# AdaLN block: chunked causal linear attention and top-2 mixture-of-experts feed-forward

A Trainium2 kernel in raw Bass, and a series of changes to it. Each change is traced through the code, then its result is given.

The kernel walks 64 tiles of 128 tokens, in groups of four, through layer norm, projections, chunked linear attention, a second layer norm and top-2 expert routing; the expert feed-forward then works on the routed rows. Each engine has its own program inside one `nc.Block`: `run_slots` calls an engine's `slot_` for each tile index, and semaphores are the only order between engines. PE writes scores and attention outputs into the four banks of `SCW` and state updates into `PM`. DVE masks the scores into `Sm`, keeps the running state in the four slots of `Sbd`, and does the routing arithmetic counted by `route`. ACT moves PSUM results to SBUF and applies exponentials and scalings, while SP and Pool handle data movement and smaller steps.

## The inputs

The reference program's inputs, by name, type and shape:

~~~text
L0_attn_x: float32 [4, 2048, 256]
L0_attn_w_qkv: float32 [768, 256]
L0_attn_w_out: float32 [256, 256]
L0_ffn_w_router: float32 [8, 256]
L0_ffn_w_gate: float32 [512, 256]
L0_ffn_w_down: float32 [8, 256, 512]
L0_c: float32 [4, 256]
L0_wmod: float32 [256, 1536]
~~~

## The kernel

This version passes the check below. Parts that the changes do not touch are left out, as marked.

~~~python
from contextlib import ExitStack
import concourse.bass as bass
from concourse import mybir
F32 = mybir.dt.float32
BF16 = mybir.dt.bfloat16
F32R = mybir.dt.float32r
I32 = mybir.dt.int32
ALU = mybir.AluOpType
ACT = mybir.ActivationFunctionType
AX_X = mybir.AxisListType.X
P = 128
D = 256
DC = D // P
H = 16
DH = D // H
HC = H // DC
VW = 32
CH = P // 2
SW = DH + 1
SPLIT = ((0, 0), (0, 1), (1, 0))
BATCH = 4
SEQ = 2048
TOK = BATCH * SEQ
TILES = TOK // P
GT = 4
GROUPS = TILES // GT
GW = GT * P
TPB = SEQ // P
GPB = TPB // GT
E = 8
F = 512
FC = F // P
CAP = 1280
SLOTS = E * CAP
ROW = D + 4 + D
BW = 256
BS = CAP // BW
EARLY = 8
PLACED = 6
BIG = 1.0e5
LN_EPS = 1e-5
DEN_EPS = 1e-6
NR = 28
def adaln_block(nc, x, wqkv, wo, wr, wg, wd, c, wmod, out, xe, mod_rows):
    with ExitStack() as ctx:
        def sb(name, shape, dt=F32):
            return ctx.enter_context(nc.sbuf_tensor(name, shape, dt))
        def ps(name):
            return ctx.enter_context(nc.psum_tensor(name, [P, 512], F32))
        def sem(name):
            return ctx.enter_context(nc.semaphore(name))
        X = sb("X", [P, TILES, D])
        QT = sb("QT", [P, 2, DC, GW])
        QM = sb("QM", [P, 2, 2, DC, P])
        KT = sb("KT", [P, 2, DC, GW])
        VA = sb("VA", [P, 2, GT, H, SW])
# ... lines 57 to 61 left out
        EX = sb("EX", [P, 2, GW])
# ... lines 63 to 66 left out
        AK = sb("AK", [P, 2 * D])
# ... lines 68 to 78 left out
        MB = sb("MB", [P, BATCH, 4, D])
# ... lines 80 to 128 left out
        with ExitStack() as attention:
            Sm = attention.enter_context(nc.sbuf_tensor("Sm", [P, 2, H, P], F32))
        QS = sb("QS", [P, 2, FC, BW], F32R)
        KS = sb("KS", [P, 2, DC, BW], F32R)
        VS = sb("VS", [P, 2, DC, BW], F32R)
        w_d_lo = sb("w_d_lo", [P, FC, D], F32R)
        Smf = Sm[:].rearrange("p a h i -> p (a h i)")
        def Smh(tp):
            return Sm[:, tp].rearrange("p h i -> p (h i)")[:, 0:H * CH].rearrange("p (r m i) -> p r m i", r=4, i=CH)
        w_ogs = [w_og[:], Smf[:, H * CH:H * CH + DC * D].rearrange("p (c n) -> p c n", c=DC)]
# ... lines 139 to 155 left out
        WD = [[wq_flat[:, k * 1024:(k + 1) * 1024].rearrange("p (f n) -> p f n", f=FC) for k in range(2)],
# ... lines 157 to 159 left out
        XT = [a.rearrange("p (k c n) -> p k c n", k=2, c=DC)
# ... lines 161 to 164 left out
        PJ0 = ps("PJ0")
        PM = ctx.enter_context(nc.psum_tensor("PM", [P, 2, 512], F32))
        PJ, MD = [PJ0[:], PM[:, 0, :]], PM[:, 1, :]
        SCW = ctx.enter_context(nc.psum_tensor("SCW", [P, 4, 512], F32))
        SC = [SCW[:, k, :] for k in range(2)]
        KR, MA = SCW[:, 2, :], SCW[:, 3, :]
        OB = SCW[:, :, 2 * P:2 * P + DC * CH].rearrange("p (b k) (c i) -> p k b c i", k=2, c=DC)
        SB = ps("SB")
        lg_ps = PJ[1][:, P:2 * P].rearrange("p (t w) -> p t w", t=GT)
        pos_sb = SB[:, 2 * P:2 * P + GT * E].rearrange("p (t e) -> p t e", t=GT)
        pos_pj = PJ[1][:, 0:GT * E].rearrange("p (t e) -> p t e", t=GT)
        last_lg = KR[:, 0:GT * 32].rearrange("p (t w) -> p t w", t=GT)
        last_pos = KR[:, 256:256 + GT * E].rearrange("p (t e) -> p t e", t=GT)
        def pos_of(g):
            return last_pos if g == GROUPS - 1 else pos_pj if g == GROUPS - 2 else pos_sb
# ... lines 180 to 206 left out
        w_hi = sem("w_hi")
        w_lo = sem("w_lo")
        h_raw = sem("h_raw")
        h_hi = sem("h_hi")
        h_lo = sem("h_lo")
        q_masked = sem("q_masked")
        scores_run = sem("scores_run")
        sc_full = sem("sc_full")
        sm_done = sem("sm_done")
        ak_full = sem("ak_full")
        ak_done = sem("ak_done")
        state_full = sem("state_full")
        state_read = sem("state_read")
# ... lines 220 to 272 left out
        N_CONST = 13
        block = ctx.enter_context(nc.Block())
        def at_least(eng, s, n):
            if not (isinstance(n, int) and n <= 0):
                eng.wait_ge(s, n)
        def run_slots(slot, early=None):
            for n in range(-8, TILES + 10):
                slot(n // 8, n % 8, n)
                if early and n < 8:
                    early(n + 8)
        def tile_ok(n):
            return 0 <= n < TILES
        def routing(n):
# ... lines 286 to 288 left out
            return n // 4 - 2, ("columns", "first", "second", "place")[n % 4]
        def group_ok(n):
            return 0 <= n < GROUPS
        def head(cc, r, s):
            return cc * HC + 2 * r + s
        def lgt_of(g):
            return (PJ[1] if g == GROUPS - 2 else MD)[:, 0:P]
        def part(k):
            return slice(CH * k, CH * k + CH)
        @block.sync
        def _(sp):
# ... lines 300 to 315 left out
            sp.dma_start(MB[:].rearrange("p b k d -> p b (k d)"),
                         mod_rows.unsqueeze(0).to_broadcast([P, BATCH, 4 * D])).then_inc(mb_in, 16)
            for g in range(4, EARLY):
                load_rows_of(g)
            def leave(g):
# ... lines 321 to 324 left out
                if g % GPB < 2:
                    at_least(sp, sent[k], g // 2 * 128)
                    sp.dma_start(Hrow[:, k, :, D + 4:ROW],
                                 MB[:, g // GPB, 3, :].unsqueeze(1).to_broadcast([P, GT, D])).then_inc(gb_in[k], 16)
            sp.wait_ge(w_lo, 1)
            sp.wait_ge(mb_in, 32)
# ... lines 331 to 346 left out
            def load_rows(ep, s, n):
                S = ep * (2 * BS) + s
# ... lines 349 to 362 left out
        def _(pool):
# ... lines 364 to 395 left out
            def breather(k):
                pool.tensor_tensor(idle[:, k:k + 1], mhalf[:, 0:1], mhalf[:, 0:1], ALU.add).then_inc(breath, 1)
            def slot_(it, j, n):
                T = it * 8 + j
                G = it * 2 + j // 4
# ... lines 401 to 449 left out
                def last_deviations(t0, t1, part):
                    ts = slice(t0, t1)
                    pool.wait_ge(vpe2, GROUPS - 1 + part)
                    pool.tensor_tensor(rs2[:, ts], vp2[:, ts], mhalf[:, ts], ALU.pow).then_inc(pow2, 1)
                    pool.wait_ge(pow2, GROUPS - 1 + part)
                    pool.tensor_tensor(nb2[:, ts], nm2[:, ts], rs2[:, ts], ALU.mult).then_inc(rstd2, 1)
# ... lines 456 to 534 left out
            def give_back(ep, s, n):
                S = ep * (2 * BS) + s
# ... lines 537 to 560 left out
        def _(act):
# ... lines 562 to 582 left out
            def stage1_transposed(G, cidx):
                N = G + 1
                act.wait_ge(pj_full, 8 * N + cidx + 1)
                at_least(act, h_lo, 2 * (N - 1) + cidx + 1)
                b = N // 4
                act.activation(hT_raw[:, cidx, :], PJ[1 - cidx][:], ACT.Identity, scale=saca[:, DC + cidx, b:b + 1],
                               bias=saca[:, cidx, b:b + 1]).then_inc(h_raw, 1)
            def stage1_hi(G, cidx):
                N = G + 1
                act.wait_ge(h_raw, 2 * N + cidx + 1)
                act.activation(hT[:, 0, cidx, :], hT_raw[:, cidx, :], ACT.Copy).then_inc(h_hi, 1)
            def stage1_qk(G, m, npar, n_next):
                N = G + 1
# ... lines 596 to 616 left out
            def columns_scaled(cidx, cols, full):
                act.wait_ge(h2t_full, full)
                act.wait_ge(col2_done, 1)
                act.activation(h2T[:, cidx, cols], PJ[cidx][:, cols], ACT.Identity,
                               scale=saca2[:, DC + cidx:DC + cidx + 1],
                               bias=saca2[:, cidx:cidx + 1]).then_inc(h2t_done, 1)
            def rows_kept(g, half):
                late = g - GROUPS + 2
                act.wait_ge(sent[g % 2], 128 * (GROUPS // 2 - 1))
                act.wait_ge(back_full, 2 * late + half + 1)
                act.activation(Hrow[:, g % 2, 2 * half:2 * half + 2, 0:D],
                               PJ[half * late][:].rearrange("p (t d) -> p t d", t=2), ACT.Copy).then_inc(rows_out, 1)
            def weights(g):
                act.wait_ge(route, NR * g + 8)
                act.activation(ee[:], lp[:], ACT.Exp).then_inc(gexp, 1)
                act.activation(e12[:, 1, :], m2[:], ACT.Exp).then_inc(gexp, 1)
                if g >= 2:
                    act.wait_ge(sent[g % 2], 128 * (g // 2))
                act.activation(Hrow[:, g % 2, :, D + 3:D + 4], rk[:, 0, :].unsqueeze(2), ACT.Copy,
                               scale=-1.0, bias=float(E)).then_inc(gexp, 1)
            def last_group():
                columns_and_keys(TILES)
                for t in range(GT - 1):
                    last_norm(t)
                act.wait_ge(lgt_full, GROUPS - 1)
                act.wait_ge(back_full, 2)
                for cidx in range(DC):
                    columns_scaled(cidx, slice(0, 3 * P), 2 * (GROUPS - 1) + cidx + 1)
                last_norm(3)
                for cidx in range(DC):
                    columns_scaled(cidx, slice(3 * P, 4 * P), 2 * GROUPS + cidx + 1)
                for half in range(2):
                    rows_kept(GROUPS - 1, half)
                weights(GROUPS - 1)
            def ln1_norm(G, gl):
                L = G + 2
# ... lines 653 to 657 left out
            def logits_kept(g):
                act.wait_ge(lgt_full, g + 1)
                act.activation(lgT[:], lgt_of(g), ACT.Copy).then_inc(lgt_done, 1)
# ... lines 661 to 663 left out
            def next_tile_queries(n):
                q1, g1 = (n + 1) % 4, (n + 1) // 4
                act.wait_ge(phi_done, 4 * g1 + 4)
                if n >= 1:
                    act.wait_ge(sc_full, n)
                for odd in range(2):
                    act.activation(QM[:, (n + 1) % 2, odd], QT[:, g1 % 2, :, q1 * P:(q1 + 1) * P], ACT.Copy,
                                   scale=parity[:, odd:odd + 1]).then_inc(q_masked, 1)
            def columns_and_keys(n):
                c0, c1 = (0 if tile_ok(n - 1) else D), (2 * D if tile_ok(n + 1) else D)
                act.wait_ge(ak_full, n + 2)
                at_least(act, op_full, n - 1)
                at_least(act, state_full, n + 1 if tile_ok(n) else n)
                act.activation(AK[:, c0:c1], MD[:, c0:c1], ACT.Copy).then_inc(ak_done, 1)
            def stage1_v(G, u, npar, n_next):
                N = G + 1
# ... lines 680 to 685 left out
            def slot_(it, j, n):
                T, G = n, n // 4
# ... lines 688 to 725 left out
                    next_tile_queries(n)
                if tile_ok(n):
                    act.wait_ge(av_done, T + 1)
                    at_least(act, on_full, T)
                    act.activation(OTs[:].rearrange("p b c k i -> p k b c i"), OB, ACT.Copy
                                   ).then_inc(ot_done, 1)
                if stage1 and q == 0:
                    stage1_transposed(G, 0)
                if routed and step == "columns":
                    logits_kept(g)
                if stage1 and q == 0:
                    stage1_hi(G, 0)
                    stage1_transposed(G, 1)
                    stage1_hi(G, 1)
                if tile_ok(n) and tile_ok(n + 1) and q != 0:
                    next_tile_queries(n)
                if group_ok(gn - 1) and q == 1:
                    ln2_norm(G, gn)
# ... lines 744 to 758 left out
            def hidden(ep, s, n):
                S = ep * (2 * BS) + s
# ... lines 761 to 770 left out
            def slots_hi(ep, s, n):
                S = ep * (2 * BS) + s
# ... lines 773 to 802 left out
        def _(dve):
            dve.memset(VA[:], 1.0).then_inc(dve_setup, 1)
            dve.wait_ge(ones_set, 1)
            def early(j):
                if j == 2:
                    dve.wait_ge(consts, N_CONST)
                    dve.tensor_reduce(parity[:, 0:1], pairmask[:], AX_X, ALU.add).then_inc(gate_fix, 1)
                    dve.wait_ge(gate_fix, 1)
                    dve.tensor_scalar(parity[:, 1:2], parity[:, 0:1], -1.0, 1.0, ALU.mult, ALU.add).then_inc(dve_setup, 1)
                    dve.wait_ge(dve_setup, 2)
                    for cc in range(DC):
                        dve.tensor_copy(headmask[:, 2 * cc:2 * cc + 2, :],
                                        parity[:].unsqueeze(2).to_broadcast([P, 2, SW])).then_inc(dve_setup, 1)
                    dve.scalar_tensor_tensor(tri64[:], tri[:, 0:CH], tri[:, CH - 1:CH], tri[:, CH:P], ALU.subtract,
                                             ALU.add).then_inc(dve_setup, 1)
                    dve.wait_ge(wq_in, 16)
                    dve.wait_ge(rstd1, 1)
                    dve.tensor_copy(w_qkv[:, 0], w_qkv_raw).then_inc(w_hi, 1)
                    dve.wait_ge(w_hi, 1)
                    dve.tensor_tensor(w_qkv[:, 1], w_qkv_raw, w_qkv[:, 0].bitcast(F32), ALU.subtract).then_inc(w_lo, 1)
                if j == 4:
                    for cidx in range(DC):
                        dve.wait_ge(h_hi, cidx + 1)
                        dve.tensor_tensor(hT[:, 1, cidx, :], hT_raw[:, cidx, :], hT[:, 0, cidx, :].bitcast(F32),
                                          ALU.subtract).then_inc(h_lo, 1)
                    dve.wait_ge(mod_mm, 3)
                    dve.tensor_copy(mod12[:, 0:2, :], OBm).then_inc(gate_fix, 1)
                    dve.tensor_scalar(mod12[:, 2, :], SBm[:, 0, :], 1.0, None, ALU.add)
                    dve.tensor_copy(mod12[:, 3, :], SBm[:, 1, :]).then_inc(gate_fix, 1)
                    dve.wait_ge(gate_fix, 3)
                    gate = mod12[:, 0:4:3, :]
                    dve.scalar_tensor_tensor(tmp, gate, -1.0, gate, ALU.mult, ALU.max)
                    dve.tensor_scalar(sgn, gate, 0.0, 2.0, ALU.is_ge, ALU.mult).then_inc(gate_fix, 1)
                    dve.wait_ge(gate_fix, 4)
                    dve.tensor_scalar(tmp, tmp, 0.25, None, ALU.max).then_inc(mb_ev, 1)
                    dve.wait_ge(mb_ev, 1)
                    dve.scalar_tensor_tensor(gate, sgn, -1.0, tmp, ALU.add, ALU.mult).then_inc(gate_fix, 1)
                if j == 10:
                    dve.wait_ge(w_hi, 2)
                    dve.tensor_tensor(w_g[:, 1], w_g_raw, w_g[:, 0].bitcast(F32), ALU.subtract).then_inc(w_lo, 1)
            OBm, SBm = (a[0:BATCH, :].rearrange("p (k d) -> p k d", k=2) for a in SC)
            def masked_scores(T):
                dve.wait_ge(sc_full, T + 1)
                at_least(dve, av_done, T - 1)
                if T == 0:
                    dve.wait_ge(dve_setup, 5)
                for b in range(2):
                    dve.tensor_tensor(Smh(T % 2)[:, 2 * b:2 * b + 2],
                                      SCW[:, 2 * b:2 * b + 2, 0:2 * P].rearrange("p r (m i) -> p r m i", i=CH),
                                      tri64[:].unsqueeze(1).unsqueeze(1).to_broadcast([P, 2, 4, CH]),
                                      ALU.mult).then_inc(sm_done, 1)
            def normalise_heads(T, first, second):
                on = MD.rearrange("p (h w) -> p h w", h=H)
                dve.wait_ge(on_full, T + 1)
                dve.tensor_scalar(den[:].unsqueeze(2), on[:, :, DH:DH + 1], DEN_EPS, None, ALU.max).then_inc(den_done, 1)
                first()
                dve.wait_ge(den_done, T + 1)
                dve.reciprocal(rden[:], den[:]).then_inc(rden_done, 1)
                second()
                dve.wait_ge(rden_done, T + 1)
                at_least(dve, ak_full, T + 1)
                dve.tensor_tensor(An[:], on[:, :, 0:DH], rden[:].unsqueeze(2).to_broadcast([P, H, DH]),
                                  ALU.mult).then_inc(an_done, 1)
            def state_at(m):
                return Sbd[:, m % 4].rearrange("p c s w -> p (c s) w")[:, :, 0:SW]
            def state(n, first, second):
# ... lines 869 to 878 left out
                dve.wait_ge(state_read, t + 1)
                dve.tensor_tensor(state_at(2 * t + 1), state_at(2 * t), Snew[:, 0], ALU.add).then_inc(sbd_half, 1)
                second()
                dve.wait_ge(sbd_half, t + 1)
                if (t + 1) % TPB == 0:
                    dve.memset(state_at(2 * t + 2), 0.0).then_inc(sbd_done, 1)
                else:
                    dve.tensor_tensor(state_at(2 * t + 2), state_at(2 * t + 1), Snew[:, 1], ALU.add).then_inc(sbd_done, 1)
            def phi(G, m, npar):
                N = G + 1
                dst = (KT if m < 2 else QT)[:, npar, m % 2, :]
                dve.wait_ge(pj_read, 6 * N + m + 1)
                dve.scalar_tensor_tensor(dst, dst, 1.0, EX[:, m % 2, :], ALU.add, ALU.min).then_inc(phi_done, 1)
            one_each = e12[:, 0, :].unsqueeze(2)
            def ln_tail(st, mv, vp, nm, s_ag, s_vp, count):
                for t in range(GT):
                    dve.bn_aggr(mv[:, t, :], st[:, t, :]).then_inc(s_ag, 1)
                dve.wait_ge(s_ag, 4 * count)
                dve.scalar_tensor_tensor(nm[:].unsqueeze(2), mv[:, :, 0:1], -1.0, one_each, ALU.mult, ALU.mult)
                dve.scalar_tensor_tensor(vp[:].unsqueeze(2), mv[:, :, 1:2], LN_EPS, one_each, ALU.add, ALU.mult
                                         ).then_inc(s_vp, 1)
            def ln1_stats(G, gp):
                L = G + 2
                dve.wait_ge(x_in[gp], 16 * (L // 2 + 1))
                for t in range(GT):
                    dve.bn_stats(st1[:, t, :], X[:, L * GT + t, :]).then_inc(bn1, 1)
            revb = rev[:].unsqueeze(1).to_broadcast([P, GT, E])
            def wide(a):
                return a.unsqueeze(2).to_broadcast([P, GT, E])
            def done(ins):
                ins.then_inc(route, 1)
            def choose(g, k):
                of = lg[:]
                if k > 0:
                    dve.wait_ge(route, NR * g + k)
                elif g == GROUPS - 1:
                    dve.wait_ge(lgt_full, GROUPS)
                else:
                    dve.wait_ge(taken, g + 1)
                if g == GROUPS - 1:
                    of = last_lg[:, :, 0:E]
                if k == 0:
                    done(dve.tensor_reduce(lmax[:], of, AX_X, ALU.max))
                elif k == 1:
                    done(dve.tensor_tensor(lp[:], of, wide(lmax[:]), ALU.subtract))
                elif k == 2:
                    done(dve.scalar_tensor_tensor(lp[:], lp[:], -104.0, wide(e12[:, 0, :]), ALU.max, ALU.mult))
                elif k == 3:
                    done(dve.scalar_tensor_tensor(cand[:], lp[:], 0.0, revb, ALU.is_equal, ALU.mult))
                elif k == 4:
                    done(dve.tensor_reduce(rk[:, 0, :], cand[:], AX_X, ALU.max))
                elif k == 5:
                    done(dve.tensor_tensor(oh[:, 0], revb, wide(rk[:, 0, :]), ALU.is_equal))
                elif k == 6:
                    done(dve.scalar_tensor_tensor(lp2[:], oh[:, 0], -1.0e30, lp[:], ALU.mult, ALU.add))
                elif k == 7:
                    done(dve.tensor_reduce(m2[:], lp2[:], AX_X, ALU.max))
                elif k == 8:
                    done(dve.tensor_tensor(cand[:], lp2[:], wide(m2[:]), ALU.is_equal))
                elif k == 9:
                    done(dve.tensor_tensor(cand[:], cand[:], revb, ALU.mult))
                elif k == 10:
                    done(dve.tensor_reduce(rk[:, 1, :], cand[:], AX_X, ALU.max))
                elif k == 11:
                    done(dve.tensor_tensor(oh[:, 1], revb, wide(rk[:, 1, :]), ALU.is_equal))
                elif k == 12:
                    done(dve.tensor_tensor(mask, oh[:, 0], oh[:, 1], ALU.add))
            def place(g, k):
                pg = g % 2
                before_step = (13, 15, 18, 20, 22, 24, 25, 26, 27)
                at = pos_of(g)
                if k == 0:
                    dve.wait_ge(pos_full, g + 1)
                elif k <= 8:
                    dve.wait_ge(route, NR * g + before_step[k])
                if k == 0:
                    done(dve.tensor_scalar(drop[:], at, float(CAP), BIG, ALU.is_ge, ALU.mult))
                    done(dve.tensor_tensor(pbase[:], at, base[:].unsqueeze(1).to_broadcast([P, GT, E]), ALU.add))
                elif k == 1:
                    with nc.allow_low_precision(reason="whole numbers up to 64 are exact"):
                        done(dve.tensor_reduce(macc[1 - g % 2], masks[:, g % 2:g % 2 + GT + 1, :].rearrange("p t e -> p e t"),
                                               AX_X, ALU.add))
                    dve.wait_ge(gexp, 3 * g + 3)
                    done(dve.tensor_reduce(esum[:], ee[:], AX_X, ALU.add))
                    done(dve.scalar_tensor_tensor(pbase[:], pbase[:], 1.0, drop[:], ALU.mult, ALU.add))
                elif k == 2:
                    done(dve.reciprocal(esum[:], esum[:]))
                    done(dve.tensor_tensor(pick[:], oh[:], pbase[:].unsqueeze(1).to_broadcast([P, 2, GT, E]),
                                           ALU.mult))
                elif k == 3:
                    done(dve.scalar_tensor_tensor(gk[:], e12[:], 1.0, esum[:].unsqueeze(1).to_broadcast([P, 2, GT]),
                                                  ALU.mult, ALU.mult))
                    done(dve.tensor_reduce(slot[:], pick[:], AX_X, ALU.add))
                elif k == 4:
                    if g >= 2:
                        dve.wait_ge(sent[pg], 128 * (g // 2))
                    done(dve.scalar_tensor_tensor(sloti[:, pg], slot[:], 1.0, e12[:, 0:1, :].to_broadcast([P, 2, GT]),
                                                  ALU.mult, ALU.mult))
                    done(dve.scalar_tensor_tensor(gk[:], slot[:], BIG / 2, gk[:], ALU.is_lt, ALU.mult))
                elif k == 5:
                    done(dve.tensor_reduce(esum[:], gk[:].rearrange("p k t -> p t k"), AX_X, ALU.add))
                elif k == 6:
                    done(dve.scalar_tensor_tensor(esum[:], esum[:], 1e-6, e12[:, 0, :], ALU.add, ALU.mult))
                elif k == 7:
                    done(dve.reciprocal(esum[:], esum[:]))
                elif k == 8:
                    row = Hrow[:, pg].rearrange("p t r -> p r t")
                    done(dve.tensor_tensor(row[:, D:D + 2, :], gk[:],
                                           esum[:].unsqueeze(1).to_broadcast([P, 2, GT]), ALU.mult))
            def add_out(T):
                xt = X[:, T, :]
                dve.wait_ge(op_full, T + 1)
                at_least(dve, x1_done, T)
                dve.tensor_tensor(xt, xt, SB[:, 0:D], ALU.add).then_inc(x1_done, 1)
            def row_stats(T):
                dve.wait_ge(x1_done, T + 1)
                dve.bn_stats(st2[:, T % GT, :], X[:, T, :]).then_inc(bn2, 1)
            def last_deviations(t0, t1, part, between):
                ts = slice(t0, t1)
                dve.wait_ge(n2_ready, 4 * (GROUPS - 1))
                dve.wait_ge(bn2, 4 * (GROUPS - 1) + t1)
                for t in range(t0, t1):
                    dve.bn_aggr(mv2[:, t, :], st2[:, t, :]).then_inc(ag2, 1)
                between()
                dve.wait_ge(ag2, 4 * (GROUPS - 1) + t1)
                dve.tensor_scalar(nm2[:, ts].unsqueeze(2), mv2[:, ts, 0:1], -1.0, None, ALU.mult)
                dve.tensor_scalar(vp2[:, ts].unsqueeze(2), mv2[:, ts, 1:2], LN_EPS, None, ALU.add).then_inc(vpe2, 1)
            def last_group():
                for k in range(2, 9):
                    place(GROUPS - 2, k)
                add_out(TILES - 1)
                row_stats(TILES - 1)
                last_deviations(GT - 1, GT, 2, lambda: None)
                for k in range(13):
                    choose(GROUPS - 1, k)
                for k in range(9):
                    place(GROUPS - 1, k)
            def slot_(it, j, n):
                T, G = n, n // 4
# ... lines 1018 to 1023 left out
                def between():
                    k = small[0]
                    small[0] += 1
                    if routed:
                        if step == "first" and k < 8 or step == "pick" and k < 13:
                            choose(g, k)
                        if step == "second" and k < 5:
                            choose(g, k + 8)
                        if step == "place" and k < (9 if n >= TILES - 3 else PLACED):
                            place(g, k)
                if n >= TILES:
                    if n == TILES:
                        last_group()
                    return
                if tile_ok(n):
                    masked_scores(T)
                if q == 1 and group_ok(gn - 1):
                    dve.wait_ge(bn2, 4 * gn)
                    ln_tail(st2, mv2, vp2, nm2, ag2, vpe2, gn)
                if step == "columns" and group_ok(g - 1):
                    for k in range(PLACED, 9):
                        place(g - 1, k)
                if stage1 and q >= 2:
                    phi(G, 2 * q - 3, npar)
                between()
                if q == 0 and group_ok(gn + 2) and gn >= 1:
                    ln1_stats(G, gp)
                if q == 2 and group_ok(gn + 2):
# ... lines 1052 to 1060 left out
                between()
                if n == TILES - 1:
                    row_stats(n - 1)
                    while small[0] < 13:
                        between()
                if tile_ok(n):
                    if step == "place":
                        normalise_heads(T, lambda: None, lambda: None)
                    else:
                        normalise_heads(T, between, between)
                if tile_ok(n - 1) and n != TILES - 1:
                    row_stats(n - 1)
                if n == TILES - 1:
                    place(GROUPS - 2, 0)
                    last_deviations(0, GT - 1, 1, lambda: place(GROUPS - 2, 1))
                if q == 0 and group_ok(gn + 2) and gn < 1:
                    ln1_stats(G, gp)
                if q == 1 and group_ok(gn + 2):
                    dve.wait_ge(bn1, 4 * (G + 3))
                while small[0] < 13:
                    between()
                if n == TILES - 3:
# ... lines 1083 to 1097 left out
            def slot_meta(ep, s, n):
# ... lines 1099 to 1103 left out
                dve.wait_ge(rows_in[s % BS], 16 * (ep * 2 + s // BS + 1))
                dve.tensor_scalar(first, row[:, :, D + 3:D + 4], eno, None, ALU.is_equal).then_inc(meta, 1)
                if n >= 2:
                    dve.wait_ge(y_sent[par], 32 * (ep * BS + s // 2))
                dve.tensor_copy(desti[par][:].unsqueeze(2), row[:, :, D + 2:D + 3]).then_inc(meta, 1)
                dve.wait_ge(meta, 5 * S + 1)
                dve.tensor_scalar(other, first, -1.0, 1.0, ALU.mult, ALU.add).then_inc(meta, 1)
                dve.tensor_tensor(wa, row[:, :, D:D + 1], first, ALU.mult)
                dve.wait_ge(meta, 5 * S + 3)
                dve.tensor_tensor(wb, row[:, :, D + 1:D + 2], other, ALU.mult).then_inc(meta, 1)
                dve.wait_ge(meta, 5 * S + 4)
                dve.tensor_tensor(w, wa, wb, ALU.add).then_inc(meta, 1)
            def weighted_rows(ep, s):
                S, par = ep * (2 * BS) + s, s % 2
                dve.wait_ge(meta, 5 * S + 5)
                for a in range(2):
                    dve.wait_ge(y_full, 2 * S + 1 + a)
                    dve.scalar_tensor_tensor(Ys[par][:, a, :], ((MA, KR), (MD, SB))[par][a][:, 0:D],
                                             bs[par][:, 8 + a:9 + a], Xr[s % BS][:, a, D + 4:ROW],
                                             ALU.mult, ALU.mult).then_inc(ys_done, 1)
            def step_b(ep, s, n, last):
                if not (last and s + 2 >= 2 * BS):
# ... lines 1126 to 1141 left out
        def _(pe):
# ... lines 1143 to 1155 left out
            def modulation(hh):
                if hh == 0:
                    pe.wait_ge(wm_in[1], 16)
                for k in range(DC):
                    last = mm(SC[hh][0:BATCH, :], cS[:, k, :], wmod_sb[:, k, (2 + 2 * hh) * D:(4 + 2 * hh) * D],
                              start=(k == 0), stop=(k == DC - 1))
                last.then_inc(mod_mm, 1)
            def early(j):
                if j == 4:
                    modulation(0)
                    modulation(1)
                if j == 7:
                    pe.wait_ge(w_in, 48)
            def scores(T):
                q, gp = T % 4, (T // 4) % 2
                if T == 0:
                    pe.wait_ge(gate_fix, 3)
                pe.wait_ge(q_masked, 2 * T + 2)
                at_least(pe, ot_done, T)
                for cc in range(DC):
                    for k in range(2):
                        for r in range(4):
                            rows = slice(32 * r, 32 * r + 32)
                            last = mm(SCW[part(k), r, cc * P:(cc + 1) * P],
                                      KT[rows, gp, cc, q * P + CH * k:q * P + CH * k + CH],
                                      QM[rows, T % 2, :, cc, part(k)], start=True, stop=True, skip_group_check=True)
                last.then_inc(scores_run, 1)
            def columns_and_keys(n):
                at_least(pe, state_read, n + 1 if tile_ok(n) else n)
                if tile_ok(n - 1):
                    pe.wait_ge(an_done, n)
                    a = An[:].rearrange("p h e -> p (h e)")
                    for cc in range(DC):
                        last = pe.transpose(MD[:, cc * P:(cc + 1) * P], a[:, cc * P:(cc + 1) * P], ident[:])
                if tile_ok(n + 1):
                    t = n + 1
                    pe.wait_ge(phi_done, 4 * (t // 4) + 2)
                    at_least(pe, ak_done, n + 1)
                    for cc in range(DC):
                        last = pe.transpose(MD[:, D + cc * P:D + (cc + 1) * P],
                                            KT[:, (t // 4) % 2, cc, (t % 4) * P:(t % 4 + 1) * P], ident[:])
                last.then_inc(ak_full, 1)
            def from_state(T):
                q, gp = T % 4, (T // 4) % 2
                pe.wait_ge(sbd_done, T + 1)
                for other in range(2):
                    if other:
                        pe.wait_ge(scores_run, T + 1)
                    for cc in range(DC):
                        for r in range(4):
                            rows, half = slice(32 * r, 32 * r + 32), slice(64 * (r % 2), 64 * (r % 2) + 64)
                            k = (r + other) % 2
                            last = mm(OB[half, k, r // 2, cc, :],
                                      Sbd[rows, (2 * T + k) % 4, cc, :, :].rearrange("p s w -> p (s w)"),
                                      QT[rows, gp, cc, q * P + CH * k:q * P + CH * k + CH], start=(cc == 0), stop=False,
                                      skip_group_check=True)
                last.then_inc(sc_full, 1)
            def from_tile(T):
                q, gp = T % 4, (T // 4) % 2
                if q % 2 == 0:
                    pe.wait_ge(pj_read, 6 * (T // 4) + 5 + q // 2)
                pe.wait_ge(sm_done, 2 * T + 2)
                for cc in range(DC):
                    for b in range(2):
                        for k in range(2):
                            for a in range(4):
                                r, s = 2 * b + a // 2, a % 2
                                last = mm(OB[32 * a:32 * a + SW, k, b, cc, :], VA[part(k), gp, q, head(cc, r, s), :],
                                          Smh(T % 2)[part(k), r, 2 * cc + s, :], start=False, stop=True,
                                          skip_group_check=True)
                last.then_inc(av_done, 1)
            def add_to_state(n, g, routed, step):
                t = n + 1
                q, gp = t % 4, (t // 4) % 2
                pe.wait_ge(ak_done, n + 2)
                if q % 2 == 0:
                    pe.wait_ge(pj_read, 6 * (t // 4) + 5 + q // 2)
                N = n // 4 + 1
                if n >= 0:
                    if n % 4 == 0:
                        pe.wait_ge(pj_read, 6 * (n // 4) + 6)
                    elif group_ok(N):
                        if n % 4 == 1:
                            pe.wait_ge(h_raw, 2 * N + 2)
                        else:
                            pe.wait_ge(pj_read, 6 * N + 2 * (n % 4) - 2)
                    if routed and step == "columns":
                        pe.wait_ge(h2t_done, 2 * g + 2)
                    if routed and step in ("first", "pick"):
                        pe.wait_ge(taken, g + 1)
                    if n == TILES - 2:
                        pe.wait_ge(h2t_done, 2 * (GROUPS - 2) + 2)
                else:
                    pe.wait_ge(pj_read, 4)
                for cc in range(DC):
                    for k in range(2):
                        for r in range(4):
                            h = head(cc, r, 0)
                            last = mm(PM[32 * r:32 * r + 32, k, cc * 2 * SW:(cc + 1) * 2 * SW],
                                      Kn[part(k), cc * P + 32 * r:cc * P + 32 * r + 32],
                                      VA[part(k), gp, q, h:h + 2, :].rearrange("p s w -> p (s w)"),
                                      start=True, stop=True, skip_group_check=True)
                last.then_inc(state_full, 1)
# ... lines 1259 to 1279 left out
            def stage1_transposes(G, gn, cidx):
                N = G + 1
# ... lines 1282 to 1291 left out
            def stage1_qk(G, m):
                N = G + 1
# ... lines 1294 to 1307 left out
            def stage1_v(G, u):
                N = G + 1
# ... lines 1310 to 1318 left out
            def h2_transposes(g, gn):
                if g >= GROUPS - 2:
                    pe.wait_ge(n2_ready, 4 * g + 4)
                else:
                    pe.wait_ge(h2_done, 4 * g + 4)
                if g >= 1:
                    pe.wait_ge(route, NR * (g - 1) + 15)
                if group_ok(gn) and g < GROUPS - 2:
                    pe.wait_ge(pj_read, 6 * gn + 6)
                else:
                    pe.wait_ge(h2t_done, 2 * g)
                if g == GROUPS - 2:
                    pe.wait_ge(col2_done, 1)
                for cc in range(DC):
                    for t in range(GT):
                        row = N2 if g == GROUPS - 2 else Hrow[:, g % 2]
                        last = pe.transpose(PJ[cc][:, t * P:(t + 1) * P], row[:, t, cc * P:(cc + 1) * P], ident[:])
                    last.then_inc(h2t_full, 1)
# ... lines 1337 to 1344 left out
            def logits(g):
                pe.wait_ge(state_read, TILES if g == GROUPS - 2 else 4 * g + 10)
                pe.wait_ge(h2t_done, 2 * g + 2)
                for cc in range(DC):
# ... lines 1349 to 1352 left out
            def logit_rows(g, gn):
                pe.wait_ge(lgt_done, g + 1)
                if group_ok(gn + 1):
                    pe.wait_ge(h_raw, 2 * (gn + 1) + 1)
                pe.transpose(PJ[1][:, P:2 * P], lgT[:], ident[:]).then_inc(lg_full, 1)
            def rows_back(g, half):
                late = g - GROUPS + 2
                pe.wait_ge(h2t_done, 2 * g + 2 + 2 * late)
                if late == 0:
                    at_least(pe, rows_out, half)
                for t in (2 * half, 2 * half + 1):
                    for cc in range(DC):
                        last = pe.transpose(PJ[half * late][:, (t % 2) * D + cc * P:(t % 2) * D + (cc + 1) * P],
                                            h2T[:, cc, t * P:(t + 1) * P], ident[:])
                last.then_inc(back_full, 1)
# ... lines 1368 to 1375 left out
            def last_logits(t0, t1):
                pe.wait_ge(ot_done, TILES)
                pe.wait_ge(h2t_done, 2 * GROUPS + (0 if t0 == 0 else 2))
                for t in range(t0, t1):
                    for cc in range(DC):
# ... lines 1381 to 1384 left out
            def last_group():
                spin(SC[0], 7)
                columns_and_keys(TILES)
                spin(SC[0], 2)
                out_product(TILES - 1)
                last_columns(0, GT - 1)
                spin(SC[0], 5)
                last_logits(0, GT - 1)
                last_columns(GT - 1, GT)
                spin(SC[0], 4)
                last_logits(GT - 1, GT)
                for half in range(2):
                    rows_back(GROUPS - 1, half)
                spin(SC[0], 6)
                positions(GROUPS - 1, GROUPS)
            def positions(g, gn):
                pe.wait_ge(route, NR * g + 13)
                if g < GROUPS - 2:
                    pe.wait_ge(x1_done, 4 * gn + (3 if g < GROUPS - 3 else 2) - 1)
                elif g == GROUPS - 2:
                    pe.wait_ge(taken, g + 1)
# ... lines 1406 to 1410 left out
                mm(all_, ones[:], macc[g % 2].unsqueeze(1).to_broadcast([P, GT, E]), start=False, stop=True,
                   skip_group_check=True).then_inc(pos_full, 1)
            def slot_(it, j, n):
                G, gn, q = n // 4, n // 4, n % 4
                stage1 = group_ok(gn + 1)
                g, step = routing(n)
                routed = group_ok(g)
                if n >= TILES:
                    if n == TILES:
                        last_group()
                    return
                if tile_ok(n):
                    if n > 0:
                        scores(n)
                    from_state(n)
                if routed and step in ("first", "pick"):
                    logit_rows(g, gn)
                if n >= -1:
                    columns_and_keys(n)
                if n == TILES - 3:
                    second_columns()
# ... lines 1432 to 1440 left out
                if routed and step == "place":
                    positions(g, gn)
                if n == TILES - 2:
                    h2_transposes(GROUPS - 2, gn)
                if n == TILES - 1:
                    rows_back(GROUPS - 2, 0)
                if n >= -1 and tile_ok(n + 1):
                    add_to_state(n, g, routed, step)
                if tile_ok(n):
                    from_tile(n)
                if routed and step == "columns":
                    logits(g)
                if n == -1:
# ... lines 1454 to 1479 left out
            pe.wait_ge(w_lo, 2)
            pe.wait_ge(sbd_done, TILES)
            pe.wait_ge(rested, GROUPS)
            spin(SB, 100)
# ... lines 1484 to 1535 left out
def kernel(L0_attn_x, L0_attn_w_qkv, L0_attn_w_out, L0_ffn_w_router, L0_ffn_w_gate, L0_ffn_w_down, L0_c, L0_wmod):
# ... lines 1537 to 1554 left out
    ins = [nc.dram_tensor(k, a.shape, F32, kind="ExternalInput").ap() for k, a in arrays.items()]
    out = nc.dram_tensor("out", (TOK, D), F32, kind="ExternalOutput").ap()
    xe = nc.dram_tensor("slot_rows", (SLOTS, ROW), F32, kind="Internal").ap()
    mod_rows = nc.dram_tensor("mod_rows", (BATCH, 4 * D), F32, kind="Internal").ap()
# ... lines 1559 to 1562 left out
~~~

## The check

Each version is built for the chip and then run in the instruction-level simulator with its race detector on. The run must end, and the outputs must be finite and agree with the reference within bounds. A version can fail by a data race (a PSUM bank conflict among them), a semaphore race, a deadlock, NaN or inf, wrong values, a read of memory that it has not written, or a refusal by the build. The simulator fills memory that was never written with NaN and refuses most reads of bytes that still belong to an earlier tile.

## Change 1, to the kernel above

~~~diff
--- before.py
+++ after.py
@@ -168,7 +168,7 @@
         SCW = ctx.enter_context(nc.psum_tensor("SCW", [P, 4, 512], F32))
         SC = [SCW[:, k, :] for k in range(2)]
         KR, MA = SCW[:, 2, :], SCW[:, 3, :]
-        OB = SCW[:, :, 2 * P:2 * P + DC * CH].rearrange("p (b k) (c i) -> p k b c i", k=2, c=DC)
+        OB = SCW[:, :, 0:DC * CH].rearrange("p (k b) (c i) -> p k b c i", k=2, c=DC)
         SB = ps("SB")
         lg_ps = PJ[1][:, P:2 * P].rearrange("p (t w) -> p t w", t=GT)
         pos_sb = SB[:, 2 * P:2 * P + GT * E].rearrange("p (t e) -> p t e", t=GT)
@@ -210,7 +210,6 @@
         h_hi = sem("h_hi")
         h_lo = sem("h_lo")
         q_masked = sem("q_masked")
-        scores_run = sem("scores_run")
         sc_full = sem("sc_full")
         sm_done = sem("sm_done")
         ak_full = sem("ak_full")
@@ -1029,7 +1028,7 @@
                             choose(g, k)
                         if step == "second" and k < 5:
                             choose(g, k + 8)
-                        if step == "place" and k < (9 if n >= TILES - 3 else PLACED):
+                        if step == "place" and k < 9:
                             place(g, k)
                 if n >= TILES:
                     if n == TILES:
@@ -1037,12 +1036,6 @@
                     return
                 if tile_ok(n):
                     masked_scores(T)
-                if q == 1 and group_ok(gn - 1):
-                    dve.wait_ge(bn2, 4 * gn)
-                    ln_tail(st2, mv2, vp2, nm2, ag2, vpe2, gn)
-                if step == "columns" and group_ok(g - 1):
-                    for k in range(PLACED, 9):
-                        place(g - 1, k)
                 if stage1 and q >= 2:
                     phi(G, 2 * q - 3, npar)
                 between()
@@ -1064,15 +1057,15 @@
                     while small[0] < 13:
                         between()
                 if tile_ok(n):
-                    if step == "place":
-                        normalise_heads(T, lambda: None, lambda: None)
-                    else:
-                        normalise_heads(T, between, between)
+                    normalise_heads(T, between, between)
                 if tile_ok(n - 1) and n != TILES - 1:
                     row_stats(n - 1)
                 if n == TILES - 1:
                     place(GROUPS - 2, 0)
                     last_deviations(0, GT - 1, 1, lambda: place(GROUPS - 2, 1))
+                if q == 0 and group_ok(gn - 1):
+                    dve.wait_ge(bn2, 4 * gn)
+                    ln_tail(st2, mv2, vp2, nm2, ag2, vpe2, gn)
                 if q == 0 and group_ok(gn + 2) and gn < 1:
                     ln1_stats(G, gp)
                 if q == 1 and group_ok(gn + 2):
@@ -1179,7 +1172,7 @@
                             last = mm(SCW[part(k), r, cc * P:(cc + 1) * P],
                                       KT[rows, gp, cc, q * P + CH * k:q * P + CH * k + CH],
                                       QM[rows, T % 2, :, cc, part(k)], start=True, stop=True, skip_group_check=True)
-                last.then_inc(scores_run, 1)
+                last.then_inc(sc_full, 1)
             def columns_and_keys(n):
                 at_least(pe, state_read, n + 1 if tile_ok(n) else n)
                 if tile_ok(n - 1):
@@ -1198,23 +1191,19 @@
             def from_state(T):
                 q, gp = T % 4, (T // 4) % 2
                 pe.wait_ge(sbd_done, T + 1)
-                for other in range(2):
-                    if other:
-                        pe.wait_ge(scores_run, T + 1)
+                for k in range(2):
+                    pe.wait_ge(sm_done, 2 * T + k + 1)
                     for cc in range(DC):
                         for r in range(4):
                             rows, half = slice(32 * r, 32 * r + 32), slice(64 * (r % 2), 64 * (r % 2) + 64)
-                            k = (r + other) % 2
-                            last = mm(OB[half, k, r // 2, cc, :],
-                                      Sbd[rows, (2 * T + k) % 4, cc, :, :].rearrange("p s w -> p (s w)"),
-                                      QT[rows, gp, cc, q * P + CH * k:q * P + CH * k + CH], start=(cc == 0), stop=False,
-                                      skip_group_check=True)
-                last.then_inc(sc_full, 1)
+                            mm(OB[half, k, r // 2, cc, :],
+                               Sbd[rows, (2 * T + k) % 4, cc, :, :].rearrange("p s w -> p (s w)"),
+                               QT[rows, gp, cc, q * P + CH * k:q * P + CH * k + CH], start=(cc == 0), stop=False,
+                               skip_group_check=True)
             def from_tile(T):
                 q, gp = T % 4, (T // 4) % 2
                 if q % 2 == 0:
                     pe.wait_ge(pj_read, 6 * (T // 4) + 5 + q // 2)
-                pe.wait_ge(sm_done, 2 * T + 2)
                 for cc in range(DC):
                     for b in range(2):
                         for k in range(2):
@@ -1419,10 +1408,8 @@
                     if n == TILES:
                         last_group()
                     return
-                if tile_ok(n):
-                    if n > 0:
-                        scores(n)
-                    from_state(n)
+                if tile_ok(n) and n > 0:
+                    scores(n)
                 if routed and step in ("first", "pick"):
                     logit_rows(g, gn)
                 if n >= -1:
@@ -1444,6 +1431,8 @@
                     h2_transposes(GROUPS - 2, gn)
                 if n == TILES - 1:
                     rows_back(GROUPS - 2, 0)
+                if tile_ok(n):
+                    from_state(n)
                 if n >= -1 and tile_ok(n + 1):
                     add_to_state(n, g, routed, step)
                 if tile_ok(n):
~~~

The change lays `OB` over the score columns, drops `scores_run`, runs `from_state` later behind `sm_done`, and moves `ln_tail` and the last `place` steps earlier. Two things are to be checked: whether each `from_state` pass writes only banks whose scores `masked_scores` has already read, and whether `state` overwrites an `Sbd` slot only after `from_state` has read it, with `sc_full` now signalled by `scores`.

`masked_scores(T)` issues two instructions: b = 0 reads banks 0 and 1, b = 1 reads banks 2 and 3, and each adds one to `sm_done`. `OB` now maps (k, b) to bank 2k + b. `from_state(T)` waits for 2T + 1 before its k = 0 matmuls (banks 0 and 1) and for 2T + 2 before k = 1 (banks 2 and 3), so each pass writes banks already read. `start=(cc == 0)` clears the bits the scores left, and `scores(T + 1)` waits for `ot_done` T + 1, after the `OTs` copy.

`state` for tile t writes `state_at(2 * t + 1)` and `state_at(2 * t + 2)`, modulo 4 the places of 2t - 3 and 2t - 2, read by `from_state(t - 2)` and `from_state(t - 1)`. Both precede `add_to_state(t - 1)` in PE's program, and matmuls complete in program order. Its last matmul raises `state_full` to t + 1. `state` waits for `state_read` t + 1, the semaphore `columns_and_keys` also awaits before reusing `MD`, half of the `PM` that update filled. The old slots are read by then. `place` steps 6 to 8 wait only for `route`, which DVE itself raises, and `ln_tail` follows `row_stats(4gn - 1)`, which brings `bn2` to 4gn.

Verdict: it passes the check.

Result: the version passed the check.

## Change 2, to the kernel above

~~~diff
--- before.py
+++ after.py
@@ -36,6 +36,7 @@
 BW = 256
 BS = CAP // BW
 EARLY = 8
+APART = (1, 2, 3)
 PLACED = 6
 BIG = 1.0e5
 LN_EPS = 1e-5
@@ -210,7 +211,6 @@
         h_hi = sem("h_hi")
         h_lo = sem("h_lo")
         q_masked = sem("q_masked")
-        scores_run = sem("scores_run")
         sc_full = sem("sc_full")
         sm_done = sem("sm_done")
         ak_full = sem("ak_full")
@@ -729,11 +729,10 @@
                     at_least(act, on_full, T)
                     act.activation(OTs[:].rearrange("p b c k i -> p k b c i"), OB, ACT.Copy
                                    ).then_inc(ot_done, 1)
-                if stage1 and q == 0:
-                    stage1_transposed(G, 0)
                 if routed and step == "columns":
                     logits_kept(g)
                 if stage1 and q == 0:
+                    stage1_transposed(G, 0)
                     stage1_hi(G, 0)
                     stage1_transposed(G, 1)
                     stage1_hi(G, 1)
@@ -1166,6 +1165,22 @@
                     modulation(1)
                 if j == 7:
                     pe.wait_ge(w_in, 48)
+            def from_state(T, others):
+                q, gp = T % 4, (T // 4) % 2
+                for other in others:
+                    if other == others[0]:
+                        pe.wait_ge(sbd_done, T + 1)
+                        if others[-1]:
+                            pe.wait_ge(sm_done, 2 * T + 2)
+                    for cc in range(DC):
+                        for r in range(4):
+                            rows, half = slice(32 * r, 32 * r + 32), slice(64 * (r % 2), 64 * (r % 2) + 64)
+                            k = (r + other) % 2
+                            last = mm(OB[half, k, r // 2, cc, :],
+                                      Sbd[rows, (2 * T + k) % 4, cc, :, :].rearrange("p s w -> p (s w)"),
+                                      QT[rows, gp, cc, q * P + CH * k:q * P + CH * k + CH], start=(cc == 0), stop=False,
+                                      skip_group_check=True)
+                return last
             def scores(T):
                 q, gp = T % 4, (T // 4) % 2
                 if T == 0:
@@ -1179,7 +1194,9 @@
                             last = mm(SCW[part(k), r, cc * P:(cc + 1) * P],
                                       KT[rows, gp, cc, q * P + CH * k:q * P + CH * k + CH],
                                       QM[rows, T % 2, :, cc, part(k)], start=True, stop=True, skip_group_check=True)
-                last.then_inc(scores_run, 1)
+                if T > 0 and q in APART:
+                    last = from_state(T, (0,))
+                last.then_inc(sc_full, 1)
             def columns_and_keys(n):
                 at_least(pe, state_read, n + 1 if tile_ok(n) else n)
                 if tile_ok(n - 1):
@@ -1195,26 +1212,10 @@
                         last = pe.transpose(MD[:, D + cc * P:D + (cc + 1) * P],
                                             KT[:, (t // 4) % 2, cc, (t % 4) * P:(t % 4 + 1) * P], ident[:])
                 last.then_inc(ak_full, 1)
-            def from_state(T):
-                q, gp = T % 4, (T // 4) % 2
-                pe.wait_ge(sbd_done, T + 1)
-                for other in range(2):
-                    if other:
-                        pe.wait_ge(scores_run, T + 1)
-                    for cc in range(DC):
-                        for r in range(4):
-                            rows, half = slice(32 * r, 32 * r + 32), slice(64 * (r % 2), 64 * (r % 2) + 64)
-                            k = (r + other) % 2
-                            last = mm(OB[half, k, r // 2, cc, :],
-                                      Sbd[rows, (2 * T + k) % 4, cc, :, :].rearrange("p s w -> p (s w)"),
-                                      QT[rows, gp, cc, q * P + CH * k:q * P + CH * k + CH], start=(cc == 0), stop=False,
-                                      skip_group_check=True)
-                last.then_inc(sc_full, 1)
             def from_tile(T):
                 q, gp = T % 4, (T // 4) % 2
                 if q % 2 == 0:
                     pe.wait_ge(pj_read, 6 * (T // 4) + 5 + q // 2)
-                pe.wait_ge(sm_done, 2 * T + 2)
                 for cc in range(DC):
                     for b in range(2):
                         for k in range(2):
@@ -1419,10 +1420,8 @@
                     if n == TILES:
                         last_group()
                     return
-                if tile_ok(n):
-                    if n > 0:
-                        scores(n)
-                    from_state(n)
+                if tile_ok(n) and n > 0:
+                    scores(n)
                 if routed and step in ("first", "pick"):
                     logit_rows(g, gn)
                 if n >= -1:
@@ -1444,6 +1443,8 @@
                     h2_transposes(GROUPS - 2, gn)
                 if n == TILES - 1:
                     rows_back(GROUPS - 2, 0)
+                if tile_ok(n):
+                    from_state(n, (1,) if n > 0 and q in APART else (0, 1))
                 if n >= -1 and tile_ok(n + 1):
                     add_to_state(n, g, routed, step)
                 if tile_ok(n):
~~~

The change drops `scores_run`, splits `from_state` around `masked_scores` for tiles in `APART`, runs it whole afterwards for the others, and puts `logits_kept` before `stage1_transposed(G, 0)`. Two things are to be checked: whether `lgt_full` can reach `g + 1` without the `h_raw` increment that now follows it, and whether every `from_state` pass reads its `Sbd` slots before `state` overwrites them.

On PE, `slot_` issues `add_to_state`, `from_tile(n)` and `logits(g)` in succession. At n % 4 == 0 the first waits on `ak_done`, `pj_read` and `h2t_done`; `logits` waits for `state_read` 4g + 10 and `h2t_done` 2g + 2. PE's printed `h_raw` waits, in `logit_rows` and under `n % 4 == 1`, belong to the next slot. `stage1_transposed(G, 0)` reads `PJ[1]`, which is `PM[:, 0, :]`, a bank `add_to_state(n)` fills, so its input is made after that update, which awaits no `h_raw` here, and only `from_tile(n)` stands between the update and `logits(g)`. `lgt_full` needs no `h_raw` increment from behind `logits_kept`.

For q in 1 to 3, pass `(0,)` sits inside `scores`, writes bank r from row group r, and asks for no `sm_done`; `sc_full` follows it. Pass `(1,)`, or `(0, 1)` at q = 0, waits for `sm_done` 2T + 2. All stand before `add_to_state(T)`. `state` for tile t replaces slots 2t - 3 and 2t - 2, of tiles t - 2 and t - 1, behind `state_full` t + 1, which counts the `PM` update of `add_to_state(t - 1)`. Every pass has read by then.

Verdict: it passes the check.

Result: the version passed the check.

## Change 3, on top of change 1

~~~diff
--- before.py
+++ after.py
@@ -921,7 +921,7 @@
                 elif k == 1:
                     done(dve.tensor_tensor(lp[:], of, wide(lmax[:]), ALU.subtract))
                 elif k == 2:
-                    done(dve.scalar_tensor_tensor(lp[:], lp[:], -104.0, wide(e12[:, 0, :]), ALU.max, ALU.mult))
+                    done(dve.tensor_scalar(lp[:], lp[:], -104.0, None, ALU.max))
                 elif k == 3:
                     done(dve.scalar_tensor_tensor(cand[:], lp[:], 0.0, revb, ALU.is_equal, ALU.mult))
                 elif k == 4:
@@ -959,25 +959,23 @@
                                                AX_X, ALU.add))
                     dve.wait_ge(gexp, 3 * g + 3)
                     done(dve.tensor_reduce(esum[:], ee[:], AX_X, ALU.add))
-                    done(dve.scalar_tensor_tensor(pbase[:], pbase[:], 1.0, drop[:], ALU.mult, ALU.add))
+                    done(dve.tensor_tensor(pbase[:], pbase[:], drop[:], ALU.add))
                 elif k == 2:
                     done(dve.reciprocal(esum[:], esum[:]))
                     done(dve.tensor_tensor(pick[:], oh[:], pbase[:].unsqueeze(1).to_broadcast([P, 2, GT, E]),
                                            ALU.mult))
                 elif k == 3:
-                    done(dve.scalar_tensor_tensor(gk[:], e12[:], 1.0, esum[:].unsqueeze(1).to_broadcast([P, 2, GT]),
-                                                  ALU.mult, ALU.mult))
+                    done(dve.tensor_tensor(gk[:], e12[:], esum[:].unsqueeze(1).to_broadcast([P, 2, GT]), ALU.mult))
                     done(dve.tensor_reduce(slot[:], pick[:], AX_X, ALU.add))
                 elif k == 4:
                     if g >= 2:
                         dve.wait_ge(sent[pg], 128 * (g // 2))
-                    done(dve.scalar_tensor_tensor(sloti[:, pg], slot[:], 1.0, e12[:, 0:1, :].to_broadcast([P, 2, GT]),
-                                                  ALU.mult, ALU.mult))
+                    done(dve.tensor_copy(sloti[:, pg], slot[:]))
                     done(dve.scalar_tensor_tensor(gk[:], slot[:], BIG / 2, gk[:], ALU.is_lt, ALU.mult))
                 elif k == 5:
                     done(dve.tensor_reduce(esum[:], gk[:].rearrange("p k t -> p t k"), AX_X, ALU.add))
                 elif k == 6:
-                    done(dve.scalar_tensor_tensor(esum[:], esum[:], 1e-6, e12[:, 0, :], ALU.add, ALU.mult))
+                    done(dve.tensor_scalar(esum[:], esum[:], 1e-6, None, ALU.add))
                 elif k == 7:
                     done(dve.reciprocal(esum[:], esum[:]))
                 elif k == 8:
@@ -1028,7 +1026,7 @@
                             choose(g, k)
                         if step == "second" and k < 5:
                             choose(g, k + 8)
-                        if step == "place" and k < 9:
+                        if step == "place" and k < (9 if n >= TILES - 3 else PLACED):
                             place(g, k)
                 if n >= TILES:
                     if n == TILES:
@@ -1036,6 +1034,12 @@
                     return
                 if tile_ok(n):
                     masked_scores(T)
+                if q == 1 and group_ok(gn - 1):
+                    dve.wait_ge(bn2, 4 * gn)
+                    ln_tail(st2, mv2, vp2, nm2, ag2, vpe2, gn)
+                if step == "columns" and group_ok(g - 1):
+                    for k in range(PLACED, 9):
+                        place(g - 1, k)
                 if stage1 and q >= 2:
                     phi(G, 2 * q - 3, npar)
                 between()
@@ -1057,15 +1061,15 @@
                     while small[0] < 13:
                         between()
                 if tile_ok(n):
-                    normalise_heads(T, between, between)
+                    if step == "place":
+                        normalise_heads(T, lambda: None, lambda: None)
+                    else:
+                        normalise_heads(T, between, between)
                 if tile_ok(n - 1) and n != TILES - 1:
                     row_stats(n - 1)
                 if n == TILES - 1:
                     place(GROUPS - 2, 0)
                     last_deviations(0, GT - 1, 1, lambda: place(GROUPS - 2, 1))
-                if q == 0 and group_ok(gn - 1):
-                    dve.wait_ge(bn2, 4 * gn)
-                    ln_tail(st2, mv2, vp2, nm2, ag2, vpe2, gn)
                 if q == 0 and group_ok(gn + 2) and gn < 1:
                     ln1_stats(G, gp)
                 if q == 1 and group_ok(gn + 2):
~~~

The change replaces several `scalar_tensor_tensor` calls in `choose` and `place` by simpler instructions, and returns `ln_tail` and the last three `place` steps to later slots. Two things are to be checked: whether the replacements, among them the `tensor_copy` into `sloti`, store the same values without the `e12` factor, and whether the postponed `place` steps keep the `route` counts in the order their waiters assume.

`e12[:, 0, :]` holds ones: `ln_tail` uses it as `one_each`, and `weights` writes only `e12[:, 1, :]`. Without that factor `max(lp, -104)` and `esum + 1e-6` are the same numbers; `pbase + drop` and `gk` lose only a factor of 1.0, and `gk` still multiplies both rows of `e12` by `esum`. The old `sloti` line formed slot times 1 times 1 in fp32 and converted on writing; `tensor_copy` converts the same whole numbers, far below 2^24. Each replacement keeps its single `done`.

`choose` raises `route` by 13 per group, and the nine `place` steps add 2, 3, 2, 2, 2, 1, 1, 1, 1, which makes `NR` = 28. Steps 6 to 8 wait for 25, 26 and 27, each the total before it. For g - 1 they run in the "columns" slot, where `between` issues nothing, and `choose(g, 0)` follows in a later slot, so 28(g - 1) + 28 precedes 28g + 1. `weights`, `positions` and `h2_transposes` wait for counts 8, 13 and 15, which `choose` and `place` step 0 supply. `ln_tail` at q = 1 finds `bn2` at 4gn from `row_stats(4gn - 1)` one slot earlier.

Verdict: it passes the check.

Result: the version passed the check.

## Change 4, on top of change 1

~~~diff
--- before.py
+++ after.py
@@ -824,6 +824,7 @@
                         dve.wait_ge(h_hi, cidx + 1)
                         dve.tensor_tensor(hT[:, 1, cidx, :], hT_raw[:, cidx, :], hT[:, 0, cidx, :].bitcast(F32),
                                           ALU.subtract).then_inc(h_lo, 1)
+                if j == 7:
                     dve.wait_ge(mod_mm, 3)
                     dve.tensor_copy(mod12[:, 0:2, :], OBm).then_inc(gate_fix, 1)
                     dve.tensor_scalar(mod12[:, 2, :], SBm[:, 0, :], 1.0, None, ALU.add)
@@ -845,11 +846,9 @@
                 at_least(dve, av_done, T - 1)
                 if T == 0:
                     dve.wait_ge(dve_setup, 5)
-                for b in range(2):
-                    dve.tensor_tensor(Smh(T % 2)[:, 2 * b:2 * b + 2],
-                                      SCW[:, 2 * b:2 * b + 2, 0:2 * P].rearrange("p r (m i) -> p r m i", i=CH),
-                                      tri64[:].unsqueeze(1).unsqueeze(1).to_broadcast([P, 2, 4, CH]),
-                                      ALU.mult).then_inc(sm_done, 1)
+                dve.tensor_tensor(Smh(T % 2), SCW[:, :, 0:2 * P].rearrange("p r (m i) -> p r m i", i=CH),
+                                  tri64[:].unsqueeze(1).unsqueeze(1).to_broadcast([P, 4, 4, CH]),
+                                  ALU.mult).then_inc(sm_done, 1)
             def normalise_heads(T, first, second):
                 on = MD.rearrange("p (h w) -> p h w", h=H)
                 dve.wait_ge(on_full, T + 1)
@@ -888,14 +887,12 @@
                 dst = (KT if m < 2 else QT)[:, npar, m % 2, :]
                 dve.wait_ge(pj_read, 6 * N + m + 1)
                 dve.scalar_tensor_tensor(dst, dst, 1.0, EX[:, m % 2, :], ALU.add, ALU.min).then_inc(phi_done, 1)
-            one_each = e12[:, 0, :].unsqueeze(2)
             def ln_tail(st, mv, vp, nm, s_ag, s_vp, count):
                 for t in range(GT):
                     dve.bn_aggr(mv[:, t, :], st[:, t, :]).then_inc(s_ag, 1)
                 dve.wait_ge(s_ag, 4 * count)
-                dve.scalar_tensor_tensor(nm[:].unsqueeze(2), mv[:, :, 0:1], -1.0, one_each, ALU.mult, ALU.mult)
-                dve.scalar_tensor_tensor(vp[:].unsqueeze(2), mv[:, :, 1:2], LN_EPS, one_each, ALU.add, ALU.mult
-                                         ).then_inc(s_vp, 1)
+                dve.tensor_scalar(nm[:].unsqueeze(2), mv[:, :, 0:1], -1.0, None, ALU.mult)
+                dve.tensor_scalar(vp[:].unsqueeze(2), mv[:, :, 1:2], LN_EPS, None, ALU.add).then_inc(s_vp, 1)
             def ln1_stats(G, gp):
                 L = G + 2
                 dve.wait_ge(x_in[gp], 16 * (L // 2 + 1))
@@ -1028,7 +1025,7 @@
                             choose(g, k)
                         if step == "second" and k < 5:
                             choose(g, k + 8)
-                        if step == "place" and k < 9:
+                        if step == "place" and k < (9 if n >= TILES - 3 else PLACED):
                             place(g, k)
                 if n >= TILES:
                     if n == TILES:
@@ -1036,6 +1033,12 @@
                     return
                 if tile_ok(n):
                     masked_scores(T)
+                if q == 1 and group_ok(gn - 1):
+                    dve.wait_ge(bn2, 4 * gn)
+                    ln_tail(st2, mv2, vp2, nm2, ag2, vpe2, gn)
+                if step == "columns" and group_ok(g - 1):
+                    for k in range(PLACED, 9):
+                        place(g - 1, k)
                 if stage1 and q >= 2:
                     phi(G, 2 * q - 3, npar)
                 between()
@@ -1057,15 +1060,15 @@
                     while small[0] < 13:
                         between()
                 if tile_ok(n):
-                    normalise_heads(T, between, between)
+                    if step == "place":
+                        normalise_heads(T, lambda: None, lambda: None)
+                    else:
+                        normalise_heads(T, between, between)
                 if tile_ok(n - 1) and n != TILES - 1:
                     row_stats(n - 1)
                 if n == TILES - 1:
                     place(GROUPS - 2, 0)
                     last_deviations(0, GT - 1, 1, lambda: place(GROUPS - 2, 1))
-                if q == 0 and group_ok(gn - 1):
-                    dve.wait_ge(bn2, 4 * gn)
-                    ln_tail(st2, mv2, vp2, nm2, ag2, vpe2, gn)
                 if q == 0 and group_ok(gn + 2) and gn < 1:
                     ln1_stats(G, gp)
                 if q == 1 and group_ok(gn + 2):
~~~

The change merges the two `masked_scores` instructions into one, moves the modulation block from `j == 4` to `j == 7`, simplifies `ln_tail`, and returns it and the last `place` steps to later slots. Two things are to be checked: whether `gate_fix` reaches the count `scores(0)` needs without a circular wait, and whether `sm_done` reaches each count that `from_state` waits for before later scores are needed.

`early(j)` runs after slot j - 8, so the block now follows slot -1 and precedes slot 0. Its two copies lift `gate_fix` from 1 to 3 behind `dve.wait_ge(mod_mm, 3)`, and PE issues `modulation(0)` and `modulation(1)` in its `early(4)`. DVE first asks for a scores product in `masked_scores(0)`, in slot 0, after the block. `scores(0)` gets its count of 3 without a circle.

`masked_scores(T)` now adds one to `sm_done`, so tile T brings it to T + 1. `from_state(T)` still waits for `2 * T + k + 1`, that is 1 and then 2 at T = 0. After `masked_scores(0)` the count is 1: the k = 0 pass goes through and PE stops at 2.

The next increment belongs to `masked_scores(1)`, which begins with `dve.wait_ge(sc_full, T + 1)`, here 2. That count comes from `scores(1)`, in PE's slot 1, behind the stopped `from_state(0)`. `add_to_state(0)` and `from_tile(0)` stand behind it too, so `state_full` stays at 1 and `av_done` at 0, and DVE and ACT stop as well. The circle is closed.

Verdict: it deadlocks.

Result: the version deadlocked.

~~~text
DeadlockException: Deadlock detected!
simulate(): machine quiescent with 40 timeline(s) still parked — deadlock:
  core 0 I-1729: parked on SemWait { wait: SyncWait { sync_type: semaphore, id: 144, ant_name: Some("av_done"), wait_mode: sem_ge_imm, wait_value: Some(1), wait_reg: None }, receive_overhead_ns: 8 }
  core 0 I-1731: parked on DeviceAcquire { device: Engine { engine: Activation, component: WAIT_STAGE }, role: OTHER, parts: DeviceParts { mask: 65535, mode: 0 } }
  core 0 I-380: parked on SemWait { wait: SyncWait { sync_type: semaphore, id: 133, ant_name: Some("h_hi"), wait_mode: sem_ge_imm, wait_value: Some(3), wait_reg: None }, receive_overhead_ns: 35 }
  core 0 I-382: parked on DeviceAcquire { device: Engine { engine: Pool, component: WAIT_STAGE }, role: OTHER, parts: DeviceParts { mask: 65535, mode: 0 } }
[cut]
~~~
